# Start-up zeroing of the border columns and border rows in Z2 and Z0 on the vector engine

A Trainium2 kernel in raw Bass, reviewed for correctness before it was run.

## The reference

~~~python
import numpy as np
import jax
import jax.numpy as jnp
def _softmax(x, axis=-1):
    return jax.nn.softmax(x, axis=axis)
def _gelu(x):
    return jax.nn.gelu(x, approximate=True)
def _silu(x):
    return jax.nn.silu(x)
def _sigmoid(x):
    return jax.nn.sigmoid(x)
def _layernorm(x, axis=-1, eps=1e-05):
    m = jnp.mean(x, axis=axis, keepdims=True)
    v = jnp.var(x, axis=axis, keepdims=True)
    return (x - m) / jnp.sqrt(v + eps)
def _scatter_add(tgt, idx, src, axis=0):
    return tgt.at[idx].add(src)
def _segment_sum(src, seg, n):
    return jax.ops.segment_sum(src, seg, n)
kernel_name = 'mk_conv_seq_d2_conv_nchw64_r2_0475f8'
def setup_inputs(seed: int=0):
    np.random.seed(seed)
    _w = jnp.asarray
    def _rec_inputs():
        import jax
        import jax.numpy as jnp
        _gk = jax.random.key(seed)
        x = 7.22e-05 + 1 * jax.random.normal(jax.random.fold_in(_gk, 1), (8, 32, 64, 64), jnp.float32)
        return x
    x = _rec_inputs()
    def _L0_conv_setup():
        import jax, jax.numpy as jnp
        import numpy as np
        K = 3
        PAD = K // 2
        CENTER = K * K // 2
        def _conv(x, w, b, pad):
            y = jax.lax.conv_general_dilated(x, w, window_strides=(1, 1), padding=[(pad, pad), (pad, pad)], dimension_numbers=('NCHW', 'OIHW', 'NCHW'))
            return y + b[None, :, None, None]
        key = jax.random.key(seed)
        k1, k2, k3 = jax.random.split(key, 3)
        B, C, H, W = (8, 32, 64, 64)
        x = jax.random.normal(k1, (B, C, H, W), dtype=jnp.float32)
        w1 = jax.random.normal(k2, (C // 2, C, 3, 3), dtype=jnp.float32) * 0.05
        b1 = jnp.zeros((C // 2,), dtype=jnp.float32)
        w2 = jax.random.normal(k3, (K * K, C // 2, 1, 1), dtype=jnp.float32) * 0.05
        b2 = jnp.zeros((K * K,), dtype=jnp.float32)
        return {'x': x, 'w1': w1, 'b1': b1, 'w2': w2, 'b2': b2}
    _L0_conv_all = _L0_conv_setup()
    _L0_conv_in = {k: v for k, v in _L0_conv_all.items() if k in ('w1', 'b1', 'w2', 'b2')}
    del _L0_conv_all
    def _L1_conv_setup():
        import jax, jax.numpy as jnp
        import numpy as np
        H_STEP = 0.1
        DEPTH = 4
        BN_EPS = 1e-05
        def project(K):
            return K - K.mean(axis=(-2, -1), keepdims=True)
        def conv3x3(x, K):
            return jax.lax.conv_general_dilated(x, K, window_strides=(1, 1), padding=[(1, 1), (1, 1)], dimension_numbers=('NCHW', 'OIHW', 'NCHW'))
        def conv3x3T(x, K):
            Kt = jnp.flip(jnp.transpose(K, (1, 0, 2, 3)), axis=(-2, -1))
            return conv3x3(x, Kt)
        def batchnorm(x, gamma, beta):
            mean = x.mean(axis=(0, 2, 3), keepdims=True)
            var = ((x - mean) ** 2).mean(axis=(0, 2, 3), keepdims=True)
            xn = (x - mean) * jax.lax.rsqrt(var + BN_EPS)
            return gamma[None, :, None, None] * xn + beta[None, :, None, None]
        def diag_imp_conv_fft(x, B, h):
            C, _, kH, kW = B.shape
            Himg, Wimg = (x.shape[-2], x.shape[-1])
            Bp = jnp.zeros((C, Himg, Wimg), dtype=x.dtype).at[:, :kH, :kW].set(B[:, 0])
            Bp = jnp.roll(Bp, shift=(-(kH // 2), -(kW // 2)), axis=(-2, -1))
            Bh = jnp.fft.fft2(Bp)
            t = 1.0 / (h * (Bh.real ** 2 + Bh.imag ** 2) + 1.0)
            xh = jnp.fft.fft2(x)
            return jnp.real(jnp.fft.ifft2(xh * t[None])).astype(x.dtype)
        key = jax.random.key(seed)
        ks = jax.random.split(key, 3)
        x = jax.random.normal(ks[0], (32, 32, 64, 64), dtype=jnp.float32)
        K = jax.random.normal(ks[1], (DEPTH, 32, 32, 3, 3), dtype=jnp.float32) * 0.001
        L = jax.random.normal(ks[2], (DEPTH, 32, 1, 3, 3), dtype=jnp.float32)
        gamma = jnp.ones((DEPTH, 32), dtype=jnp.float32)
        beta = jnp.zeros((DEPTH, 32), dtype=jnp.float32)
        return {'x': x, 'K': K, 'L': L, 'gamma': gamma, 'beta': beta}
    _L1_conv_all = _L1_conv_setup()
    _L1_conv_in = {k: v for k, v in _L1_conv_all.items() if k in ('K', 'L', 'gamma', 'beta')}
    del _L1_conv_all
    return {'x': x, 'L0_conv_w1': _L0_conv_in['w1'], 'L0_conv_b1': _L0_conv_in['b1'], 'L0_conv_w2': _L0_conv_in['w2'], 'L0_conv_b2': _L0_conv_in['b2'], 'L1_conv_K': _L1_conv_in['K'], 'L1_conv_L': _L1_conv_in['L'], 'L1_conv_gamma': _L1_conv_in['gamma'], 'L1_conv_beta': _L1_conv_in['beta']}
def reference(x, L0_conv_w1, L0_conv_b1, L0_conv_w2, L0_conv_b2, L1_conv_K, L1_conv_L, L1_conv_gamma, L1_conv_beta):
    import jax
    import jax.numpy as jnp
    def _L0_conv_ref(x, w1, b1, w2, b2):
        import jax, jax.numpy as jnp
        import numpy as np
        K = 3
        PAD = K // 2
        CENTER = K * K // 2
        def _conv(x, w, b, pad):
            y = jax.lax.conv_general_dilated(x, w, window_strides=(1, 1), padding=[(pad, pad), (pad, pad)], dimension_numbers=('NCHW', 'OIHW', 'NCHW'))
            return y + b[None, :, None, None]
        B, C, H, W = x.shape
        h = _conv(x, w1, b1, pad=1)
        h = jnp.where(h >= 0, h, 0.2 * h)
        w_lp = jax.nn.softmax(_conv(h, w2, b2, pad=0), axis=1)
        delta = jnp.zeros_like(w_lp).at[:, CENTER].set(1.0)
        w_hp = delta - w_lp
        xp = jnp.pad(x, ((0, 0), (0, 0), (PAD, PAD), (PAD, PAD)))
        high = jnp.zeros_like(x)
        for i in range(K):
            for j in range(K):
                k = i * K + j
                high = high + xp[:, :, i:i + H, j:j + W] * w_hp[:, k:k + 1]
        return x + high
    def _L1_conv_ref(x, K, L, gamma, beta):
        import jax, jax.numpy as jnp
        import numpy as np
        H_STEP = 0.1
        DEPTH = 4
        BN_EPS = 1e-05
        def project(K):
            return K - K.mean(axis=(-2, -1), keepdims=True)
        def conv3x3(x, K):
            return jax.lax.conv_general_dilated(x, K, window_strides=(1, 1), padding=[(1, 1), (1, 1)], dimension_numbers=('NCHW', 'OIHW', 'NCHW'))
        def conv3x3T(x, K):
            Kt = jnp.flip(jnp.transpose(K, (1, 0, 2, 3)), axis=(-2, -1))
            return conv3x3(x, Kt)
        def batchnorm(x, gamma, beta):
            mean = x.mean(axis=(0, 2, 3), keepdims=True)
            var = ((x - mean) ** 2).mean(axis=(0, 2, 3), keepdims=True)
            xn = (x - mean) * jax.lax.rsqrt(var + BN_EPS)
            return gamma[None, :, None, None] * xn + beta[None, :, None, None]
        def diag_imp_conv_fft(x, B, h):
            C, _, kH, kW = B.shape
            Himg, Wimg = (x.shape[-2], x.shape[-1])
            Bp = jnp.zeros((C, Himg, Wimg), dtype=x.dtype).at[:, :kH, :kW].set(B[:, 0])
            Bp = jnp.roll(Bp, shift=(-(kH // 2), -(kW // 2)), axis=(-2, -1))
            Bh = jnp.fft.fft2(Bp)
            t = 1.0 / (h * (Bh.real ** 2 + Bh.imag ** 2) + 1.0)
            xh = jnp.fft.fft2(x)
            return jnp.real(jnp.fft.ifft2(xh * t[None])).astype(x.dtype)
        h = H_STEP
        for j in range(K.shape[0]):
            Kj = project(K[j])
            Lj = project(L[j])
            z = conv3x3(x, Kj)
            z = batchnorm(z, gamma[j], beta[j])
            z = jax.nn.relu(z)
            z = conv3x3T(z, Kj)
            x = x + h * z
            x = batchnorm(x, gamma[j], beta[j])
            x = diag_imp_conv_fft(x, Lj, h)
        return x
    def _gn(v, G=32, eps=1e-05):
        B_, C_, H_, W_ = v.shape
        g = v.reshape(B_, G, C_ // G, H_, W_)
        m = jnp.mean(g, axis=(2, 3, 4), keepdims=True)
        s = jnp.var(g, axis=(2, 3, 4), keepdims=True)
        return ((g - m) / jnp.sqrt(s + eps)).reshape(v.shape)
    def _ln_c(v, eps=1e-06):
        m = jnp.mean(v, axis=1, keepdims=True)
        s = jnp.var(v, axis=1, keepdims=True)
        return (v - m) / jnp.sqrt(s + eps)
    def _ln_t(v, eps=1e-05):
        m = jnp.mean(v, axis=-1, keepdims=True)
        s = jnp.var(v, axis=-1, keepdims=True)
        return (v - m) / jnp.sqrt(s + eps)
    def _to_tokens(v):
        B_, C_, H_, W_ = v.shape
        return v.reshape(B_, C_, H_ * W_).transpose(0, 2, 1)
    def _from_tokens(t, like):
        B_, C_, H_, W_ = like.shape
        return t.transpose(0, 2, 1).reshape(B_, C_, H_, W_)
    x = _L0_conv_ref(x, L0_conv_w1, L0_conv_b1, L0_conv_w2, L0_conv_b2)
    x = _L1_conv_ref(x, L1_conv_K, L1_conv_L, L1_conv_gamma, L1_conv_beta)
    return x
_drawn_inputs = setup_inputs
def setup_inputs(seed=0):
    import zlib
    import numpy as np
    out = dict(_drawn_inputs(seed))
    spreads = {'L0_conv_b1': (0.0, 2.0),
     'L0_conv_b2': (0.0, 0.412),
     'L1_conv_gamma': (1.0, 0.2),
     'L1_conv_beta': (0.0, 0.1)}
    factors = {'L1_conv_K': 22.264, 'L0_conv_w1': 2.785}
    for name, (base, spread) in spreads.items():
        noise = np.random.default_rng([zlib.crc32(name.encode()), seed]).standard_normal(out[name].shape)
        drawn = base * np.exp(spread * noise) if base else spread * noise
        out[name] = jnp.asarray(drawn.astype(out[name].dtype))
    for name, factor in factors.items():
        out[name] = (out[name] * factor).astype(out[name].dtype)
    return out
~~~

## The kernel before

This version failed with a data race:

~~~text
RaceCondition: Single-core race (core 0)
WRITE(Z2) without proper synchronization with prior op WRITE(Z2) which is DVE instruction #1, but this WRITE is only synchronized with DVE instructions through #0.
Prior Instruction I-1707 : DVE Memset out=[dt.float32@Z2_set:[[8856, 128], [2214, 4], [65, 32]]] mode=Const constant=0 
Current Instruction I-1715 : DVE Memset out=[dt.float32@Z2_set:[[8856, 32], [2214, 4], [1, 130]]] mode=Const constant=0 
~~~

Parts that the change does not touch are left out, as marked.

~~~python
import numpy as np
import concourse.bass as bass
from concourse import mybir
from contextlib import ExitStack
B, C, H, W = 8, 32, 64, 64
R = 128 // C
G = H // R
BP = B // 2
TAPS = 9
HID = C // 2
DEPTH = 4
STEP = 0.1
BN_EPS = 1e-5
LEAK = 0.2
LINE = W + 1
ROW = 2 * W
GROUP = ROW + 2
REG = G * GROUP + 4
REG2 = (G + 1) * GROUP + 4
CH = 4
Q = G // CH
NCH = BP * Q
N = CH * ROW
BANKS = 8
WORK = 2048
SL = W // 2
PAIRS = NCH // 2
C_ID, C_FW, C_FH, C_IH, C_IW, C_HH, C_HC, C_AVG, C_ERE, C_EIM = (128 * i for i in range(10))
C_CS = 10 * 128
C_ONE = C_CS + SL
C_SGN = C_ONE + 1
C_MASK = C_SGN + 1
C_ALL = C_MASK + 2
P_K = 0
P_F = P_K + 2 * TAPS * C
P_GB = P_F + 2 * 2 * 3 * C
P_L = P_GB + 2
P_L9 = P_L + C * 3
P_ALL = P_L9 + C * TAPS
BEHIND = 7
# ... lines 41 to 103 left out
ORDER = prologue_order()
NUMBER = {}
# ... lines 106 to 109 left out
def build(nc, x_in, par, w1, b1, w2, b2, cst, sel, idb, out):
    f32, bf16 = mybir.dt.float32, mybir.dt.bfloat16
    ALU, ACT, AX = mybir.AluOpType, mybir.ActivationFunctionType, mybir.AxisListType.X
    with ExitStack() as ctx:
        def sb(name, cols, dt=f32, parts=128):
            return ctx.enter_context(nc.sbuf_tensor(name, [parts, cols], dt))
        def sem(name):
            return ctx.enter_context(nc.semaphore(name))
        X0 = sb("X0", BP * REG)
        X2 = sb("X2", BP * REG2)
        Z0 = sb("Z0", BP * REG)
        Z2 = sb("Z2", BP * REG2)
        work = [sb(f"work{i}", WORK) for i in range(5)]
        turned, freqw, spec, rest, backw0 = work
# ... lines 124 to 141 left out
        psum = ctx.enter_context(nc.psum_tensor("psum", [128, BANKS, N], f32))
        def cm(c, n=128, k=128):
            return cstS[0:k, c:c + n]
        def rows(t, reg, bp, g, n, shift=0, p0=0, p1=128):
            o = bp * reg + g * GROUP + 2 + 2 * shift
            return t[p0:p1, o:o + n * GROUP].rearrange("p (r w) -> p r w", w=GROUP)[:, :, 0:ROW]
        def lines(t, reg, bp, g, n, shift=0, p0=0, p1=128):
            o = bp * reg + g * GROUP + 1 + shift
            return t[p0:p1, o:o + n * GROUP].rearrange("p (r w) -> p r w", w=LINE)[:, :, 0:W]
        def planar(bp, p0=0, p1=128):
            return Z2[p0:p1, bp * REG2:bp * REG2 + G * ROW].rearrange("p (g b w) -> p g b w", b=2, w=W)
        def bank(n):
            return psum[:, n % BANKS, :]
# ... lines 155 to 159 left out
        par_in = sem("par_in")
        zeroed = sem("zeroed")
        around_in = [sem(f"rows_around_loaded{i}") for i in range(BP + 1)]
        x_in_sem = [sem(f"x_loaded{i}") for i in range(BP + 1)]
# ... lines 164 to 233 left out
        def shift_two(eng, dst, src, bp, done):
            s, d, n = bp * REG, bp * REG2, G * GROUP
            eng.dma_start(dst[0:2 * C, d + GROUP:d + GROUP + n], src[2 * C:128, s:s + n]).then_inc(done, 16)
            eng.dma_start(dst[2 * C:128, d:d + n], src[0:2 * C, s:s + n]).then_inc(done, 16)
        LOADED = 16 * 2 * R
        @block.sync
        def _(sp):
            bk = Bank(sp)
            sp.dma_start(w1S[:, :], w1).then_inc(hconv_consts, 16)
            load(sp, Z2, REG2, 0, -1, 0, G // 2, around_in[0])
            sp.dma_start(b1S[:, :], b1).then_inc(hconv_consts, 16)
            sp.dma_start(w2S[:, :], w2).then_inc(logit_consts, 16)
            sp.dma_start(b2S[:, :], b2).then_inc(logit_consts, 16)
            load(sp, Z2, REG2, 0, -1, G // 2, G, around_in[1])
            sp.dma_start(idbS[:, :], idb).then_inc(logit_consts, 16)
            sp.dma_start(selS[:, :], sel).then_inc(logit_consts, 16)
            load(sp, X2, REG2, 0, 0, 0, G // 2, x_in_sem[0])
            sp.dma_start(cstS[:, :], cst).then_inc(consts_in, 16)
            load(sp, X2, REG2, 0, 0, G // 2, G, x_in_sem[1])
            load(sp, Z2, REG2, 1, -1, 0, G, around_in[2])
            load(sp, Z0, REG, 1, 1, 0, G, around_in[2])
            sp.dma_start(parS[:, :], par[0]).then_inc(par_in, 16)
            load(sp, X2, REG2, 1, 0, 0, G, x_in_sem[2])
            for bp in range(2, BP):
                load(sp, Z2, REG2, bp, -1, 0, G, around_in[bp + 1])
                load(sp, Z0, REG, bp, 1, 0, G, around_in[bp + 1])
                load(sp, X2, REG2, bp, 0, 0, G, x_in_sem[bp + 1])
            for j in range(DEPTH):
                for bp in range(BP):
# ... lines 263 to 268 left out
                for bp in range(BP):
                    for q in range(Q):
                        bk.result(NUMBER["conv1", j, bp * Q + q])
                    shift_two(sp, Z2, Z0, bp, z2_in[bp])
                if j + 1 < DEPTH:
                    sp.wait_ge(prep_done, j + 1)
# ... lines 275 to 284 left out
        def _(pool):
            bk = Bank(pool)
            def finish(c):
# ... lines 288 to 290 left out
                bk.result(NUMBER["sum", c])
                mixed = rows(X0, REG, c // Q, CH * (c % Q), CH).rearrange("p g (w b) -> p g b w", b=2)
                two_x, less = (t.rearrange("p (g b w) -> p g b w", b=2, w=W) for t in (two_x_slot, accP[c % 2]))
                nc.gpsimd.tensor_tensor(mixed, two_x, less, op=ALU.subtract).then_inc(x_first, 1)
                if c % Q == Q - 1:
                    bp = c // Q
                    pool.wait_ge(x_first, c + 1)
                    nc.gpsimd.memset(X2[0:2 * C, bp * REG2:bp * REG2 + GROUP], 0.0).then_inc(edges, 1)
                    nc.gpsimd.memset(Z2[0:2 * C, bp * REG2:bp * REG2 + GROUP], 0.0).then_inc(edges, 1)
                    nc.gpsimd.memset(Z0[:, bp * REG:bp * REG + G * GROUP].rearrange("p (r w) -> p r w", w=GROUP)[:, :, 0:2],
                                     0.0).then_inc(edges, 1)
            for c in range(NCH):
                taps_, first = pool_taps(c), pool_products(c)
                for k in range(1, len(taps_)):
                    if k == 1:
                        bk.result(NUMBER["spread", c, 0])
                        if c >= 2:
                            pool.wait_ge(x_first, c - 1)
                        a = pool_slot[first % 4]
                    else:
                        pool.wait_ge(pool_sums, first - c + k - 1)
                        a = accP[c % 2]
                    bk.result(NUMBER["spread", c, taps_[k]])
                    nc.gpsimd.tensor_tensor(accP[c % 2], a, pool_slot[(first + k) % 4], op=ALU.add)\
                        .then_inc(pool_sums, 1)
                finish(c - 1)
            finish(NCH - 1)
        @block.scalar
        def _(act):
            load(act, Z0, REG, 0, 1, 0, G // 2, around_in[0])
            load(act, Z0, REG, 0, 1, G // 2, G, around_in[1])
            bk = Bank(act)
            def keep_hidden(p):
                n = NUMBER["hidden", p]
                bk.full(n)
                nc.scalar.activation(hid[:, N * (p % 2):N * (p % 2) + N], bank(n), ACT.Identity,
                                     bias=b1S[:, 0:1]).then_inc(drained[n % BANKS], 1)
            def exps(h):
                o = 288 * (h % 2)
                bk.result(NUMBER["logits", h])
                nc.scalar.activation(ex[:, o:o + 288], lgt[:, o:o + 288], ACT.Exp).then_inc(exp_out, 1)
            def cut(h, i):
                act.wait_ge(to_cut, 3 * h + i + 1)
                if i == 0 and h > 1:
                    bk.full(NUMBER["probsT", 2 * h - 3])
                g = slice(8 * (h % 2), 8 * (h % 2) + 8)
                nc.scalar.activation(part[:, g, i], (r4 if i else p4)[:, g], ACT.Copy).then_inc(parts_cut, 1)
            def keep_probs(c):
                n = NUMBER["probsT", c]
                bk.full(n)
                nc.scalar.activation(pT[0:108, N * (c % Q):N * (c % Q) + N], bank(n).bitcast(bf16)[0:108, 0:N],
                                     ACT.Copy).then_inc(drained[n % BANKS], 1)
            def keep_conv1(j, c):
                n = NUMBER["conv1", j, c]
                bk.full(n)
                nc.scalar.activation(rows(Z0, REG, c // Q, CH * (c % Q), CH), by_row(bank(n)),
                                     ACT.Identity).then_inc(drained[n % BANKS], 1)
            act.wait_ge(hconv_consts, 32)
            keep_hidden(0)
            exps(0)
            keep_hidden(1)
            for i in range(3):
                cut(0, i)
            keep_probs(0)
            keep_probs(1)
            for c in range(NCH):
                if c % 2 == 0 and c + 2 < NCH:
                    exps(c // 2 + 1)
                if c % 2 and c // 2 + 2 < PAIRS:
                    keep_hidden(c // 2 + 2)
                if c % 2 and c + 1 < NCH:
                    cut((c + 1) // 2, 2)
                if c >= BEHIND:
                    keep_conv1(0, c - BEHIND)
                if c % 2 == 0 and c + 2 < NCH:
                    cut(c // 2 + 1, 0)
                    cut(c // 2 + 1, 1)
                if c % 2 and c + 1 < NCH:
                    keep_probs(c + 1)
                    keep_probs(c + 2)
            nc.scalar.activation(small[:, 20:21], cm(C_AVG, 1), ACT.Sqrt)
            for c in range(NCH - BEHIND, NCH):
                keep_conv1(0, c)
            def square(j, i):
                n = NUMBER["table", j, i]
                bk.full(n)
                nc.scalar.activation(turned[:, N * i:N * i + N], bank(n), ACT.Square).then_inc(drained[n % BANKS], 1)
            def root(j, which):
                bk.result(NUMBER["var", j, which])
                nc.scalar.activation(small[:, 8:9], small[:, 7:8], ACT.Sqrt).then_inc(std_ready, 1)
            def norm_relu(bp, g, n):
                parts = [(Z0, REG, g, n, 0, 128)]
                if g == 0:
                    parts += [(Z2, REG2, 0, 1, 2 * C, 128), (Z2, REG2, 1, n, 0, 128)]
                elif g + n < G:
                    parts += [(Z2, REG2, g + 1, n, 0, 128)]
                else:
                    parts += [(Z2, REG2, g + 1, n - 1, 0, 128), (Z2, REG2, G, 1, 0, 2 * C)]
                for t, reg, g, n, p0, p1 in parts:
                    z = rows(t, reg, bp, g, n, 0, p0, p1)
                    last = nc.scalar.activation(z, z, ACT.Relu, bias=small[p0:p1, 13:14], scale=small[p0:p1, 12:13])
                last.then_inc(relu_done, 1)
            def relu_pair(j, bp):
                act.wait_ge(z2_in[bp], 32 * (j + 1))
                norm_relu(bp, 0, CH)
                norm_relu(bp, CH, G - CH)
            def keep_turned(j, c):
                n, q = NUMBER["turn", j, c], c % Q
                bk.full(n)
                dst = turned[:, :].rearrange("p (c h) -> p h c", h=H)[:, 16 * q:16 * q + 16, :]
                nc.scalar.activation(dst, bank(n).rearrange("p (h c) -> p h c", c=C),
                                     ACT.Identity).then_inc(drained[n % BANKS], 1)
            def keep_slot0(j, bp):
                n = NUMBER["slot0c", j, bp]
                bk.full(n)
                nc.scalar.activation(spec[:, :].rearrange("p (a s) -> p a s", s=SL)[:, :, 0], bank(n)[:, 0:2 * C],
                                     ACT.Identity).then_inc(drained[n % BANKS], 1)
            def keep_invH(j, c):
                n = NUMBER["invH", j, c]
                bk.full(n)
                for dst, src in back_from_h(n, c // Q, c % Q):
                    last = nc.scalar.activation(dst, src, ACT.Identity)
                last.then_inc(drained[n % BANKS], 1)
            def keep_invW(j, c):
                n = NUMBER["invW", j, c]
                if c == 0:
                    act.wait_ge(bn_ready, 2 * j + 2)
                bk.full(n)
                if j == DEPTH - 1:
                    dst = planar(c // Q)[:, CH * (c % Q):CH * (c % Q) + CH]
                    src = bank(n).rearrange("p (g w b) -> p g b w", g=CH, b=2)
                else:
                    dst, src = rows(X0, REG, c // Q, CH * (c % Q), CH), by_row(bank(n))
                nc.scalar.activation(dst, src, ACT.Identity, bias=small[:, 13:14],
                                     scale=small[:, 12:13]).then_inc(drained[n % BANKS], 1)
            for j in range(DEPTH):
                for what, *at in layer_steps(j):
                    if (what, at) == ("var", [j, 1]):
                        root(j, 1)
                        act.wait_ge(bn_ready, 2 * j + 1)
                        relu_pair(j, 0)
                        for i in range(4):
                            square(j, i)
                        relu_pair(j, 1)
                        relu_pair(j, 2)
                        act.wait_ge(table_done, j + 1)
                    elif (what, at) == ("var", [j, 2]):
                        root(j, 2)
                    elif what == "turn":
                        keep_turned(*at)
                        if at == [j, Q - 1]:
                            relu_pair(j, 3)
                    elif what == "slot0c":
                        keep_slot0(*at)
                    elif what == "invH" and not turned_by_dve(at[1] // Q, at[1] % Q):
                        keep_invH(*at)
                    elif what == "invW":
                        keep_invW(*at)
                    elif what == "conv1":
                        keep_conv1(*at)
            store(act, BP - 1, 1, G // 2, G)
        @block.vector
        def _(dve):
            count = [0]
            def step(ins):
                ins.then_inc(link_s, 1)
                count[0] += 1
            def link(ins):
                step(ins)
                dve.wait_ge(link_s, count[0])
            def prepare(j):
                if j == 0:
                    dve.wait_ge(consts_in, 16)
                dve.wait_ge(par_in, 16 * (j + 1))
                link(nc.vector.tensor_reduce(ksum[:, :], parS[:, P_K:P_F].rearrange("p (k t o) -> p k o t", k=2, t=TAPS),
                                             op=ALU.add, axis=AX))
                for k in range(2):
                    for form in range(2):
                        o = (2 * k + form) * 3 * C
                        w = wts[:, o:o + 3 * C].rearrange("p (d o) -> p d o", o=C)
                        m = ksum[:, C * k:C * k + C].unsqueeze(1).broadcast_to([128, 3, C])
                        f = parS[:, P_F + o:P_F + o + 3 * C].rearrange("p (d o) -> p d o", o=C)
                        nc.vector.scalar_tensor_tensor(w, in0=m, scalar=cstS[:, C_MASK + form:C_MASK + form + 1], in1=f,
                                                       op0=ALU.mult, op1=ALU.add)
                nc.vector.tensor_copy(small[:, 14:16], parS[:, P_GB:P_GB + 2]).then_inc(weights_ready, 1)
            def prepare_taps(j):
                ml = lsum[:, 0:C]
                row = lsum[:, C:4 * C].rearrange("p (c t) -> p c t", t=3)
                al, be = lsum[:, 4 * C:5 * C], lsum[:, 5 * C:6 * C]
                link(nc.vector.tensor_reduce(ml, parS[0:12, P_L9:P_ALL].rearrange("p (c t) -> p c t", t=TAPS),
                                             op=ALU.add, axis=AX))
                link(nc.vector.scalar_tensor_tensor(row, in0=ml.unsqueeze(2).broadcast_to([12, C, 3]), scalar=-1.0 / TAPS,
                                                    in1=parS[0:12, P_L:P_L9].rearrange("p (c t) -> p c t", t=3),
                                                    op0=ALU.mult, op1=ALU.add))
                nc.vector.tensor_scalar(al, row[:, :, 1], cstS[0:12, C_ONE:C_ONE + 1], None, ALU.mult)
                link(nc.vector.scalar_tensor_tensor(be, in0=row[:, :, 0], scalar=cstS[0:12, C_SGN:C_SGN + 1],
                                                    in1=row[:, :, 2], op0=ALU.mult, op1=ALU.add))
                t3 = taps[:, :].rearrange("p (c s) -> p c s", s=SL)
                link(nc.vector.tensor_tensor(t3, be.unsqueeze(2).broadcast_to([12, C, SL]),
                                             cstS[0:12, C_CS:C_CS + SL].unsqueeze(1).broadcast_to([12, C, SL]),
                                             op=ALU.mult))
                nc.vector.tensor_tensor(t3, t3, al.unsqueeze(2).broadcast_to([12, C, SL]), op=ALU.add)\
                    .then_inc(prep_done, 1)
                dve.wait_ge(prep_done, j + 1)
            for t, reg, line, zeros in ((Z2, REG2, LINE, 1), (Z0, REG, LINE, 1), (X2, REG2, LINE, 1), (X0, REG, GROUP, 2)):
                v = t[:, :].rearrange("p (b s) -> p b s", s=reg)
                nc.vector.memset(v[:, :, 0:G * GROUP].rearrange("p b (r w) -> p b r w", w=line)[:, :, :, 0:zeros], 0.0)
                nc.vector.memset(v[:, :, G * GROUP:reg], 0.0)
            v = Z2[0:C, :].rearrange("p (b s) -> p b s", s=REG2)
            nc.vector.memset(v[:, :, 0:GROUP], 0.0)
            v = Z0[3 * C:128, :].rearrange("p (b s) -> p b s", s=REG)
            nc.vector.memset(v[:, :, (G - 1) * GROUP:G * GROUP], 0.0).then_inc(zeroed, 1)
            bk = Bank(dve)
            z3 = lgt.rearrange("p (s k) -> p s k", k=TAPS)
            e3 = ex.rearrange("p (s k) -> p s k", k=TAPS)
            q3 = pr.rearrange("p (s k) -> p s k", k=TAPS)
            def leaky(p):
                bk.result(NUMBER["hidden", p])
                u = hid[:, N * (p % 2):N * (p % 2) + N]
                nc.vector.scalar_tensor_tensor(u, in0=u, scalar=LEAK, in1=u, op0=ALU.mult,
                                               op1=ALU.max).then_inc(hid_ready, 1)
            def less_max(h, i):
                n = NUMBER["logits", h]
                s = slice(32 * (h % 2), 32 * (h % 2) + 32)
                z = bank(n)[:, 0:288].rearrange("p (s k) -> p s k", k=TAPS)
                if i == 0:
                    bk.full(n)
                    step(nc.vector.tensor_reduce(mx[:, s], z, op=ALU.max, axis=AX))
                else:
                    dve.wait_ge(link_s, count[0])
                    nc.vector.tensor_tensor(z3[:, s], z, mx[:, s].unsqueeze(2).broadcast_to([128, 32, TAPS]),
                                            op=ALU.subtract).then_inc(drained[n % BANKS], 1)
            def probabilities(h, i):
                s, g = slice(32 * (h % 2), 32 * (h % 2) + 32), slice(8 * (h % 2), 8 * (h % 2) + 8)
                if i == 0:
                    dve.wait_ge(exp_out, h + 1)
                elif i < 3:
                    dve.wait_ge(link_s, count[0])
                else:
                    dve.wait_ge(parts_cut, 3 * h + i - 2)
                if i == 0:
                    step(nc.vector.tensor_reduce(sm[:, s], e3[:, s], op=ALU.add, axis=AX))
                elif i == 1:
                    step(nc.vector.reciprocal(rc[:, s], sm[:, s]))
                elif i == 2:
                    nc.vector.tensor_tensor(q3[:, s], e3[:, s], rc[:, s].unsqueeze(2).broadcast_to([128, 32, TAPS]),
                                            op=ALU.mult).then_inc(to_cut, 1)
                else:
                    before = p4 if i == 3 else r4
                    nc.vector.tensor_tensor(r4[:, g], before[:, g], part[:, g, i - 3], op=ALU.subtract).then_inc(to_cut, 1)
            def two_x_less(c):
                n = NUMBER["sum", c]
                bk.full(n)
                if c:
                    dve.wait_ge(x_first, c)
                nc.vector.scalar_tensor_tensor(by_line(two_x_slot), in0=lines(X2, REG2, c // Q, CH * (c % Q), CH), scalar=2.0,
                                               in1=by_line(bank(n)), op0=ALU.mult, op1=ALU.subtract)\
                    .then_inc(drained[n % BANKS], 1)
            def conv1_stats(j, c):
                bk.result(NUMBER["conv1", j, c])
                return nc.vector.bn_stats(stats[:, 6 * c:6 * c + 6], rows(Z0, REG, c // Q, CH * (c % Q), CH))
            leaky(0)
            for i in range(2):
                less_max(0, i)
            leaky(1)
            for i in range(5):
                probabilities(0, i)
            for c in range(NCH):
                bp, q = divmod(c, Q)
                if c % 2 == 0 if bp == 0 else q == 0:
                    dve.wait_ge(around_in[c // 2 if bp == 0 else bp + 1], 2 * LOADED)
                    dve.wait_ge(x_in_sem[c // 2 if bp == 0 else bp + 1], LOADED)
                for k in range(TAPS):
                    di, dj = k // 3, k % 3
                    src = (lines(Z2, REG2, bp, CH * q, CH, dj - 1), lines(X2, REG2, bp, CH * q, CH, dj - 1),
                           lines(Z0, REG, bp, CH * q, CH, dj - 1))[di]
                    n = NUMBER["spread", c, k]
                    bk.full(n)
                    if k in pool_taps(c):
                        m = pool_products(c) + pool_taps(c).index(k)
                        if m >= 4:
                            e = max(i for i in range(c + 1) if pool_products(i) <= m - 4)
                            dve.wait_ge(pool_sums, pool_products(e) - e + max(m - 4 - pool_products(e), 1))
                        dst = pool_slot[m % 4]
                    else:
                        dst = pe_product(c, pe_taps(c).index(k))
                    nc.vector.tensor_tensor(by_line(dst), src, by_line(bank(n)), op=ALU.mult)\
                        .then_inc(drained[n % BANKS], 1)
                    if k == 1 and c % 2 and c // 2 + 2 < PAIRS:
                        leaky(c // 2 + 2)
                    if k == 5 and c > 0:
                        two_x_less(c - 1)
                    if c % 2 == 0 and c + 2 < NCH:
                        if k < 2:
                            less_max(c // 2 + 1, k)
                        if k in (4, 5, 6, 8):
                            probabilities(c // 2 + 1, min(k - 4, 3))
                    if c % 2 and c + 1 < NCH and k == 1:
                        probabilities((c + 1) // 2, 4)
                    if k == 7 and c >= BEHIND:
                        conv1_stats(0, c - BEHIND)
                if c == 3:
                    prepare(0)
            two_x_less(NCH - 1)
            prepare_taps(0)
            for c in range(NCH - BEHIND, NCH):
                ins = conv1_stats(0, c)
            link(ins)
            S = lambda i: small[:, i:i + 1]
            def aggregate():
                nc.vector.tensor_copy(S(16), S(14))
                nc.vector.bn_aggr(small[:, 0:2], stats[:, :]).then_inc(mean_in, 1)
            def spread_of_means(j, which):
                n = NUMBER["mean", j, which]
                bk.full(n)
                nc.vector.tensor_copy(S(2), bank(n)[:, 0:1]).then_inc(drained[n % BANKS], 1)
                bk.result(n)
                nc.vector.tensor_scalar(S(11), S(2), -1.0, None, ALU.mult)
                link(nc.vector.tensor_tensor(S(3), S(0), S(2), op=ALU.subtract))
                nc.vector.scalar_tensor_tensor(S(4), in0=S(3), scalar=S(3), in1=S(1), op0=ALU.mult,
                                               op1=ALU.add).then_inc(var_in, 1)
            def variance(j, which):
                n = NUMBER["var", j, which]
                bk.full(n)
                nc.vector.tensor_scalar(S(7), bank(n)[:, 0:1], BN_EPS, None, ALU.add).then_inc(drained[n % BANKS], 1)
            def scale_and_bias(j, which):
                dve.wait_ge(std_ready, 2 * j + which)
                link(nc.vector.reciprocal(S(9), S(8)))
                link(nc.vector.scalar_tensor_tensor(S(10), in0=S(9), scalar=S(9), in1=S(7), op0=ALU.mult, op1=ALU.mult))
                link(nc.vector.tensor_scalar(S(10), S(10), -0.5, 1.5, ALU.mult, ALU.add))
                link(nc.vector.scalar_tensor_tensor(S(12), in0=S(10), scalar=S(9), in1=S(14), op0=ALU.mult, op1=ALU.mult))
                nc.vector.scalar_tensor_tensor(S(13), in0=S(11), scalar=S(12), in1=S(15), op0=ALU.mult,
                                               op1=ALU.add).then_inc(bn_ready, 1)
            def make_table(j):
                for i in range(4):
                    bk.result(NUMBER["table", j, i])
                link(nc.vector.tensor_tensor(tabT[:, :], turned[:, 0:1024], turned[:, 1024:2048], op=ALU.add))
                link(nc.vector.tensor_scalar(tabT[:, :], tabT[:, :], STEP, 1.0, ALU.mult, ALU.add))
                nc.vector.reciprocal(tabT[:, :], tabT[:, :]).then_inc(table_done, 1)
                dve.wait_ge(table_done, j + 1)
            def add_conv2(j, c):
                n = NUMBER["conv2", j, c]
                bk.full(n)
                xc = rows(X0, REG, c // Q, CH * (c % Q), CH)
                nc.vector.scalar_tensor_tensor(xc, in0=by_row(bank(n)), scalar=STEP, in1=xc, op0=ALU.mult,
                                               op1=ALU.add).then_inc(drained[n % BANKS], 1)
                bk.result(n)
                return nc.vector.bn_stats(stats[:, 6 * c:6 * c + 6], xc)
            def keep_fwdW(j, c):
                n = NUMBER["fwdW", j, c]
                bk.full(n)
                for dst, src in forth_from_w(n, c % Q):
                    last = nc.vector.tensor_copy(dst, src)
                last.then_inc(drained[n % BANKS], 1)
            def scale_slot0(j, bp):
                n = NUMBER["slot0", j, bp]
                bk.full(n)
                t0 = tabT[:, :].rearrange("p (c s) -> p c s", s=SL)[:, :, 0:1].broadcast_to([128, C, 2])
                nc.vector.tensor_tensor(slot0.rearrange("p (c b) -> p c b", b=2),
                                        bank(n)[:, 0:2 * C].rearrange("p (c b) -> p c b", b=2), t0, op=ALU.mult)\
                    .then_inc(drained[n % BANKS], 1)
            def scale_fwdH(j, c):
                n, q = NUMBER["fwdH", j, c], c % Q
                bk.full(n)
                src = bank(n)[:, 0:16 * (SL - 1)].rearrange("p (c b s) -> p c b s", c=8, b=2)
                tt = tabT[:, 8 * SL * q:8 * SL * (q + 1)].rearrange("p (c s) -> p c s", s=SL)[:, :, 1:SL]\
                    .unsqueeze(2).broadcast_to([128, 8, 2, SL - 1])
                to = spec[:, N * q:N * q + N].rearrange("p (c b s) -> p c b s", c=8, b=2)[:, :, :, 1:SL]
                nc.vector.tensor_tensor(to, src, tt, op=ALU.mult).then_inc(drained[n % BANKS], 1)
            def keep_invH(j, c):
                n = NUMBER["invH", j, c]
                bk.full(n)
                for dst, src in back_from_h(n, c // Q, c % Q):
                    last = nc.vector.tensor_copy(dst, src)
                last.then_inc(drained[n % BANKS], 1)
            for j in range(DEPTH):
                aggregate()
                for what, *at in layer_steps(j):
                    if what == "mean":
                        spread_of_means(*at)
                    elif what == "var":
                        variance(*at)
                        if at[1] == 1:
                            scale_and_bias(j, 1)
                            make_table(j)
                    elif what == "conv2":
                        ins = add_conv2(*at)
                        if at[1] == NCH - 1:
                            link(ins)
                            aggregate()
                    elif what == "fwdW":
                        keep_fwdW(*at)
                    elif what == "slot0":
                        scale_slot0(*at)
                    elif what == "fwdH":
                        scale_fwdH(*at)
                        if at[1] == 2 * Q:
                            scale_and_bias(j, 2)
                        if at[1] == 2 * Q + 3 and j + 1 < DEPTH:
                            prepare(j + 1)
                    elif what == "invH" and turned_by_dve(at[1] // Q, at[1] % Q):
                        keep_invH(*at)
                    elif what == "conv1":
                        ins = conv1_stats(*at)
                        if at[1] == 6:
                            prepare_taps(j + 1)
                        if at[1] == NCH - 1:
                            link(ins)
        @block.tensor
        def _(pe):
            bk = Bank(pe)
            def conv(n, c, X, X2_, weights, shifts=range(3)):
# ... lines 703 to 706 left out
                for dj in shifts:
                    for r in range(R):
                        form, src, g = ((1, X2_, CH * q), (0, X, CH * q), (1, X, CH * q), (0, X2_, CH * q + 1))[r]
                        reg = REG2 if r in (0, 3) else REG
                        o = form * 3 * C + dj * C
                        last = nc.tensor.matmul(out_b[C * r:C * r + C, :], weights[:, o:o + C],
# ... lines 713 to 725 left out
            def hidden(p, dj):
# ... lines 727 to 731 left out
                for t in range(4):
                    src, reg = ((Z2, REG2), (Z0, REG))[t % 2]
                    q = 2 * half + t // 2
                    last = nc.tensor.matmul(bank(n)[C * t:C * t + C, :], w1S[:, C * dj:C * dj + C],
# ... lines 736 to 773 left out
            def spread(c, k):
# ... lines 775 to 778 left out
                nc.tensor.matmul(bank(n), selS[:, 128 * k:128 * k + 128], pT[0:108, N * (c % Q):N * (c % Q) + N],
                                 start=True, stop=True).then_inc(filled[n % BANKS], 1)
            pe.wait_ge(zeroed, 1)
            pe.wait_ge(hconv_consts, 32)
            for (what, *at), i in ORDER:
# ... lines 784 to 809 left out
            def conv2(j, c):
                if c % Q < 2:
                    pe.wait_ge(relu_done, 2 * BP * j + 2 * (c // Q) + 1 + c % Q)
                conv(NUMBER["conv2", j, c], c, Z0, Z2, wts[:, 2 * 3 * C:])
            def turn(j, c):
                n, (bp, q) = NUMBER["turn", j, c], divmod(c, Q)
                bk.claim(n)
                bk.result(NUMBER["conv2", j, c])
                for g in range(CH):
                    last = nc.tensor.transpose(bank(n)[:, 128 * g:128 * g + 128],
                                               rows(X0, REG, bp, CH * q + g, 1)[:, 0], cm(C_ID))
                last.then_inc(filled[n % BANKS], 1)
            def forward_w(j, c):
# ... lines 823 to 943 left out
def kernel(x, L0_conv_w1, L0_conv_b1, L0_conv_w2, L0_conv_b2, L1_conv_K, L1_conv_L, L1_conv_gamma, L1_conv_beta):
# ... lines 945 to 972 left out
    arrays = {
        "x": x, "par": par, "w1": np.ascontiguousarray(w1p).reshape(128, -1), "b1": np.tile(b1, 8).reshape(128, 1),
        "w2": w2p.reshape(128, -1), "b2": np.concatenate([np.tile(b2, 2 * R), np.ones(128, np.float32)]).reshape(1, -1),
# ... lines 976 to 978 left out
    args = [nc.dram_tensor(n, a.shape, mybir.dt.from_np(a.dtype), kind="ExternalInput").ap() for n, a in arrays.items()]
    out = nc.dram_tensor("out", (B, C, H, W), mybir.dt.float32, kind="ExternalOutput").ap()
# ... lines 981 to 984 left out
~~~

## The change

The vector engine clears the padding of Z2, Z0, X2 and X0 while the input rows stream in by DMA. Two more memsets clear the rows that lie outside the image: the row above it in Z2 and the row below it in Z0. The new version limits those two memsets to the 64 data columns of each 65-column line. The column 0 of each line is already cleared by the earlier strided memset, so no two start-up memsets touch the same element and none needs to wait for another.

~~~diff
--- before.py
+++ after.py
@@ -495,12 +495,12 @@
             for t, reg, line, zeros in ((Z2, REG2, LINE, 1), (Z0, REG, LINE, 1), (X2, REG2, LINE, 1), (X0, REG, GROUP, 2)):
                 v = t[:, :].rearrange("p (b s) -> p b s", s=reg)
                 nc.vector.memset(v[:, :, 0:G * GROUP].rearrange("p b (r w) -> p b r w", w=line)[:, :, :, 0:zeros], 0.0)
                 nc.vector.memset(v[:, :, G * GROUP:reg], 0.0)
-            v = Z2[0:C, :].rearrange("p (b s) -> p b s", s=REG2)
-            nc.vector.memset(v[:, :, 0:GROUP], 0.0)
-            v = Z0[3 * C:128, :].rearrange("p (b s) -> p b s", s=REG)
-            nc.vector.memset(v[:, :, (G - 1) * GROUP:G * GROUP], 0.0).then_inc(zeroed, 1)
+            v = Z2[0:C, :].rearrange("p (b s) -> p b s", s=REG2)[:, :, 0:GROUP]
+            nc.vector.memset(v.rearrange("p b (r w) -> p b r w", w=LINE)[:, :, :, 1:], 0.0)
+            v = Z0[3 * C:128, :].rearrange("p (b s) -> p b s", s=REG)[:, :, (G - 1) * GROUP:G * GROUP]
+            nc.vector.memset(v.rearrange("p b (r w) -> p b r w", w=LINE)[:, :, :, 1:], 0.0).then_inc(zeroed, 1)
             bk = Bank(dve)
             z3 = lgt.rearrange("p (s k) -> p s k", k=TAPS)
             e3 = ex.rearrange("p (s k) -> p s k", k=TAPS)
             q3 = pr.rearrange("p (s k) -> p s k", k=TAPS)
~~~

## The check

The check is the build for the chip, then a run in the instruction-level simulator with its race detector on. The run must end, and the outputs must be finite and agree with the reference within bounds. The ways it can end:

A. it passes
B. a data race: two accesses to the same memory (SBUF, PSUM or DRAM) that nothing orders, a PSUM bank conflict among them
C. a semaphore race: a wait that different increments can meet, or an increment or clear that is not ordered with a wait and can change what the wait sees
D. deadlock or hang: instructions wait on each other for ever, whether the build finds the cycle, the simulator stops, or the run times out
E. NaN or inf turns up in an output or on the way
F. wrong values: finite, but they differ from the reference by more than the check allows
G. a read of memory that was never written or still holds another tile's data, or an access out of bounds
H. the build refuses the kernel: no space, an operand or instruction that the hardware rules do not allow, or a check of the builder such as low-precision accumulation
I. the chip stops the program with an error

## The review, before the run

**Sizes.** G = 16, LINE = 65, GROUP = 130, REG = 2084, REG2 = 2214, BP = 4.

**Z2 memsets.**
- The strided memset writes columns 0, 65, … 2015 of each region. The tail memset writes 2080..2213.
- The old border memset wrote 0..129 on partitions 0..31, so it met the strided one at 0 and 65. That is the reported pair, I-1707 against I-1715.
- The new one splits 130 into 2 × 65 and takes `1:`, so it writes 1..64 and 66..129. It shares nothing with the other two, and their union still covers the border row.

**Z0 memsets.**
- The border group is 1950..2079, and 1950 = 30 × 65, so the split falls on line starts.
- The new memset writes 1951..2014 and 2016..2079. The strided one owns 1950 and 2015, and the tail owns 2080..2083. This pair would have raced next in the old code, and it is closed too.
- X2 and X0 have only the strided and tail memsets, which are disjoint.

**Detector precision.** In the failed run the Z2 tail memset interleaved with the strided one over four regions and was not reported. Bounding ranges are therefore not what is compared, and interleaved disjoint patterns should pass.

**Operand form.** The new pattern is [32][4][2][64] in fp32. It has the same rank as the existing X0 memset, starts at partition 0 or 96, and takes its partitions from dim 0. The open slice `1:` is ordinary.

**Memsets against input DMAs.** The loads do not appear to wait for `zeroed`. In the layout of `lines`, data sits in columns 1..64 of each line, so the strided zeros are not touched. Image row -1 (Z2, r = 0, g = 0) and row 64 (Z0, r = 3, g = 15) do not exist, so no load should write there. The body of `load` is not shown. The element set cleared in total is unchanged.

**Memsets against readers.**
- `zeroed` rises on the last memset. `pe.wait_ge(zeroed, 1)` precedes all PE work.
- DVE's first later step, `leaky(0)`, waits for `bk.result(NUMBER["hidden", p])`. That comes from ACT, which waited for PE. DVE is thus ordered behind its own memsets before it reads any padding.
- Pool starts only after `spread` results, so it is ordered as well.

**Edge columns in `lines`.** Shift +1 on the last line reads column 2080, which the tail memset zeroed. Shift -1 reads column 0. No unwritten read.

**Change of layout after the prologue.**
- Pool clears X2 and Z2 group 0 on partitions 0..63, and Z0 columns 0:2, after `pool.wait_ge(x_first, c + 1)`.
- That wait follows `bk.result(NUMBER["sum", c])`, drained by `two_x_less(c)`. DVE issues it after every product of chunk c, so all line-layout reads of that region are over.
- `shift_two` writes groups 1..16 on the lower half and 0..15 on the upper, disjoint from Pool's group 0. Group 16 of the upper half keeps its start-up zeros.

**Other hand-offs.**
- `two_x_slot` is guarded by `dve.wait_ge(x_first, c)`, and `accP` by `x_first >= c - 1`.
- The `r4` chain is ordered through `to_cut` and `parts_cut`: three of each per pair, and the waits 3h+1..3h+3 match.
- On even trips ACT issues `keep_conv1(0, c - BEHIND)` before the cuts 0 and 1 of the same trip. DVE's `conv1_stats` at k = 7 therefore does not form a cycle with `probabilities(…, 3)` at k = 8.
- `small` columns 14..15 are rewritten only after a `link` in `prepare`, which follows the read in `scale_and_bias`.

**Numerics.** The same zeros are written, so results do not move.

**Least trusted place.** The earlier run stopped at the ninth DVE instruction, so the rest of this version has no run behind it. The weakest part is the hand-over from line layout to interleaved rows, where the waits on `edges` and `x_first` in the sync and tensor queues lie in lines not shown. If `edges` is not waited for before Z0 is copied into Z2, a second race would appear. No visible line points to one.

Chances: A 0.66, B 0.14, C 0.02, D 0.04, E 0.02, F 0.06, G 0.02, H 0.03, I 0.01.

Forecast: A.

## The result

The version failed with a data race.

~~~text
RaceCondition: Single-core race (core 0)
READ(Z2) without proper synchronization with prior op WRITE(Z2) which is Activation instruction #592, but this READ is only synchronized with Activation instructions through #585. The current op is SDMA packets on HWDGE queue of Activation (qActDynamicHW) engines 0,1,2,3,4,5,6,7,8,9,10,11,12,13,14,15 (#16 on engine 0).
Prior Instruction I-1698 : ACT Activation wait:S[bank_filled6]>=88 out=[dt.float32@Z2_set+7666:[[8856, 128], [1, 512]]] in=[dt.float32@psum_set+3072:[[4096, 128], [128, 4], [1, 2], [2, 64]], dt.float32@small_set+13:[[32, 128], [1, 1]], dt.float32@small_set+12:[[32, 128], [1, 1]], 0] func=ActivationFunctionType.Identity  update:S[bank_drained6]++1
Current Instruction I-1701 : ACT DMACopy out=[dt.float32@out_set+919552:[[4096, 32], [256, 8], [1, 64]]] in=[dt.float32@Z2_set+7730:[[8856, 32], [128, 8], [1, 64]]] queue=qActDynamicHW mode=Copy oob_is_err=True cce_op=AluOpType.bypass single_packet=False ant_dge_precooked=True  update:S[out_done]+=16
~~~

## The repair

A later version passed the same check. Against the failing version:

~~~diff
--- before.py
+++ after.py
@@ -442,18 +442,20 @@
                             relu_pair(j, 3)
                     elif what == "slot0c":
                         keep_slot0(*at)
                     elif what == "invH" and not turned_by_dve(at[1] // Q, at[1] % Q):
                         keep_invH(*at)
                     elif what == "invW":
                         keep_invW(*at)
                     elif what == "conv1":
                         keep_conv1(*at)
+            for q in range(2, Q):
+                bk.result(NUMBER["invW", DEPTH - 1, (BP - 1) * Q + q])
             store(act, BP - 1, 1, G // 2, G)
         @block.vector
         def _(dve):
             count = [0]
             def step(ins):
                 ins.then_inc(link_s, 1)
                 count[0] += 1
             def link(ins):
                 step(ins)
~~~

## Why

The fault is at the end of the scalar block. After the layer loop the code runs `store(act, BP - 1, 1, G // 2, G)`, with no visible wait between the loop and that call. The data that `store` sends out is written by the same engine in `keep_invW`, through the branch `if j == DEPTH - 1:` with `dst = planar(c // Q)[:, CH * (c % Q):CH * (c % Q) + CH]`.

The offsets in the message identify both accesses.

- **The write, I-1698.** It starts at Z2 element 7666. `REG2` is 2214, so region bp = 3 starts at 6642, and 7666 − 6642 = 1024 = 8 × `ROW`. It covers 512 contiguous elements, which are groups 8 to 11. That is `keep_invW(3, 14)`, with bp = 3 and q = 2. The operands `small_set+13` and `small_set+12` match its bias and scale.
- **The read, I-1701.** It starts at 7730 = 6642 + 1024 + 64, which is group 8, b = 1. It takes eight runs of 64 elements, 128 apart, on 32 partitions. These are groups 8 to 15, the `G // 2, G` of the call.
- **The overlap.** The write ends at 8177. The read's fourth run is 8114 to 8177, so four of the eight runs come from chunk 14. The other four come from chunk 15.

The order of events is as follows. ACT issues the ACTIVATE for chunk 14, which raises `bank_drained6` when it completes. ACT then reaches the store and hands the copy to its DMA queue. Program order on ACT places the issue of the copy after the issue of the ACTIVATE, but nothing makes the copy wait for the ACTIVATE's write. ACT had learnt of its own completions only as far as #585, and the write is #592. The printed copy carries only an update of `out_done` and no wait.

The change under review did not cause this. The store call is identical in the version before, which stopped earlier on the pair of Z2 memsets. That pair is not reported in this run. The later version adds nothing to the memsets and passes, so the memset change did its own job and uncovered the next race.

The repair adds two lines before the store: `for q in range(2, Q):` and `bk.result(NUMBER["invW", DEPTH - 1, (BP - 1) * Q + q])`. With `Q` = 4 these name chunks 14 and 15, exactly the two that write groups 8 to 15. The body of `Bank.result` is left out. Its other uses show its role: the sync engine calls it on `conv1` results before `shift_two`, and DVE calls it before `bn_stats` on what ACT wrote. It must wait for the `drained` increment that the ACTIVATE itself carries. This is a cure, because the copy now starts only after both writes have signalled completion. No other line changes.

The evidence leaves three points open. The bodies of `store` and `layer_steps` are not shown. The report names only chunk 14, and a report for chunk 15 if only q = 2 were awaited is not run. Which wait gave the ordering through #585 cannot be read off.

## On a chip

Harm is possible on a chip: the copy could send out bytes of Z2 that the last ACTIVATEs had not yet written, giving wrong rows in the last image with no error. The Trainium skill, "PSUM — Partial Sum Buffer", says a sequencer waits only until earlier instructions are dispatched and not until they complete, and "DMA: Bandwidth & Descriptors" says any semaphore wait of a DMA happens on the issuing sequencer before dispatch. That the copy's first reads would actually overtake the ACTIVATE is an inference and not run.

## The review in hindsight

The review forecast A and gave B 0.14. It was right that the changed memsets are disjoint, and right that "the rest of this version has no run behind it". It then closed the matter with "No visible line points to one". No run contradicts that for the race on `edges` it had just described, but as a statement about any second race it was wrong.

The review followed Z2 from the line layout to the interleaved rows and stopped there. Z2 has a third use: in the last layer `keep_invW` fills it through `planar`, and `store(act, BP - 1, 1, G // 2, G)` reads it. The store appears nowhere in the review, so its ordering was taken for granted.

Both ends were visible. `keep_invW` ends in `.then_inc(drained[n % BANKS], 1)`, so its completion has a semaphore. The store follows the loop directly, with no `bk.result` before it. The sync block shows the contrast: `bk.result(NUMBER["conv1", j, bp * Q + q])` stands before `shift_two`, which also copies what ACT wrote. The body of `store` is left out, so a wait inside it could not be excluded. The call still belonged on the list of open places, ahead of the hand-over that the review named.

## What to carry to other kernels

A DMA issued by the engine that computed its source is not ordered behind that computation by program order; look for a wait that covers the producing instruction's completion, or an explicit drain, before every such copy. When a version stopped early on a race, a correct fix lets the run go on into code that no run has checked, so follow each buffer through to its last reader, the output store included. Where one queue waits before a copy and another queue makes the same kind of copy without a wait, suspect the second.
